# Rescheduling of the last attention unit's softmax normalisation, and the work behind it, among the first steps of the shared feed-forward phase

A Trainium2 kernel in raw Bass, reviewed for correctness before it was run.

## The reference

~~~python
import numpy as np
import jax
import jax.numpy as jnp
def _softmax(x, axis=-1):
    return jax.nn.softmax(x, axis=axis)
def _gelu(x):
    return jax.nn.gelu(x, approximate=True)
def _silu(x):
    return jax.nn.silu(x)
def _sigmoid(x):
    return jax.nn.sigmoid(x)
def _layernorm(x, axis=-1, eps=1e-05):
    m = jnp.mean(x, axis=axis, keepdims=True)
    v = jnp.var(x, axis=axis, keepdims=True)
    return (x - m) / jnp.sqrt(v + eps)
def _scatter_add(tgt, idx, src, axis=0):
    return tgt.at[idx].add(src)
def _segment_sum(src, seg, n):
    return jax.ops.segment_sum(src, seg, n)
kernel_name = 'mk_sandwich_d1_jaxref_r4_3aec03'
def setup_inputs(seed: int=0):
    np.random.seed(seed)
    _w = jnp.asarray
    def _L0_attn_setup():
        import jax, jax.numpy as jnp
        import numpy as np
        import math
        DIM = 512
        NUM_HEADS = 16
        HEAD_DIM = DIM // NUM_HEADS
        LATENT = 128
        B, S = (2, 512)
        def _linear_params(key, d_in, d_out):
            kw, kb = jax.random.split(key)
            W = jax.random.normal(kw, (d_in, d_out), dtype=jnp.float32) * 0.02
            b = jax.random.normal(kb, (d_out,), dtype=jnp.float32) * 0.02
            return (W, b)
        def _rope_pe(seq_len, dim):
            pos = jnp.arange(seq_len, dtype=jnp.float32)[:, None]
            div = jnp.exp(jnp.arange(0, dim, 2, dtype=jnp.float32) * (-math.log(10000.0) / dim))
            pe = jnp.zeros((seq_len, dim), dtype=jnp.float32)
            pe = pe.at[:, 0::2].set(jnp.sin(pos * div))
            pe = pe.at[:, 1::2].set(jnp.cos(pos * div))
            return pe
        key = jax.random.key(seed)
        ks = jax.random.split(key, 9)
        x = jax.random.normal(ks[0], (B, S, DIM), dtype=jnp.float32)
        W_DKV, b_DKV = _linear_params(ks[1], DIM, LATENT)
        W_DQ, b_DQ = _linear_params(ks[2], DIM, LATENT)
        W_UK, b_UK = _linear_params(ks[3], LATENT, DIM)
        W_UV, b_UV = _linear_params(ks[4], LATENT, DIM)
        W_UQ, b_UQ = _linear_params(ks[5], LATENT, DIM)
        W_KR, b_KR = _linear_params(ks[6], DIM, HEAD_DIM)
        W_QR, b_QR = _linear_params(ks[7], DIM, HEAD_DIM)
        W_O, b_O = _linear_params(ks[8], DIM, DIM)
        return dict(x=x, W_DKV=W_DKV, b_DKV=b_DKV, W_DQ=W_DQ, b_DQ=b_DQ, W_UK=W_UK, b_UK=b_UK, W_UV=W_UV, b_UV=b_UV, W_UQ=W_UQ, b_UQ=b_UQ, W_KR=W_KR, b_KR=b_KR, W_QR=W_QR, b_QR=b_QR, W_O=W_O, b_O=b_O)
    _L0_attn_in = _L0_attn_setup()
    def _L0_ffn_setup():
        import jax, jax.numpy as jnp
        import numpy as np
        HIDDEN = 512
        MOE_INTER = 256
        SHARED_INTER = 1024
        N_EXPERTS = 16
        TOP_K = 2
        N_GROUP = 4
        TOPK_GROUP = 2
        NORM_TOPK_PROB = True
        ROUTED_SCALING = 1.0
        def relu2(x):
            r = jax.nn.relu(x)
            return r * r
        def _get_topk_indices(scores, e_bias):
            T, E = scores.shape
            s = scores + e_bias[None, :]
            gsz = E // N_GROUP
            group_scores = jax.lax.top_k(s.reshape(T, N_GROUP, gsz), 2)[0].sum(-1)
            group_idx = jax.lax.top_k(group_scores, TOPK_GROUP)[1]
            group_mask = jnp.zeros((T, N_GROUP), dtype=bool).at[jnp.arange(T)[:, None], group_idx].set(True)
            score_mask = jnp.repeat(group_mask, gsz, axis=1)
            masked = jnp.where(score_mask, s, 0.0)
            topk_indices = jax.lax.top_k(masked, TOP_K)[1]
            return jax.lax.stop_gradient(topk_indices)
        def _router(x_flat, router_weight, e_bias):
            logits = jnp.einsum('th,eh->te', x_flat.astype(jnp.float32), router_weight.astype(jnp.float32))
            scores = jax.nn.sigmoid(logits)
            topk_indices = _get_topk_indices(scores, e_bias)
            topk_weights = jnp.take_along_axis(scores, topk_indices, axis=1)
            if NORM_TOPK_PROB:
                topk_weights = topk_weights / (topk_weights.sum(-1, keepdims=True) + 1e-20)
            return (topk_indices, topk_weights * ROUTED_SCALING)
        key = jax.random.key(seed)
        ks = jax.random.split(key, 6)
        s = 0.02
        hidden_states = jax.random.normal(ks[0], (1, 512, HIDDEN), dtype=jnp.float32)
        router_weight = jax.random.normal(ks[1], (N_EXPERTS, HIDDEN), dtype=jnp.float32) * s
        e_bias = jnp.zeros((N_EXPERTS,), dtype=jnp.float32)
        w_up = jax.random.normal(ks[2], (N_EXPERTS, HIDDEN, MOE_INTER), dtype=jnp.float32) * s
        w_down = jax.random.normal(ks[3], (N_EXPERTS, MOE_INTER, HIDDEN), dtype=jnp.float32) * s
        shared_up = jax.random.normal(ks[4], (HIDDEN, SHARED_INTER), dtype=jnp.float32) * s
        shared_down = jax.random.normal(ks[5], (SHARED_INTER, HIDDEN), dtype=jnp.float32) * s
        return {'hidden_states': hidden_states, 'router_weight': router_weight, 'e_bias': e_bias, 'w_up': w_up, 'w_down': w_down, 'shared_up': shared_up, 'shared_down': shared_down}
    _L0_ffn_in = _L0_ffn_setup()
    _d = {'L0_attn_x': _L0_attn_in['x'], 'L0_attn_W_DKV': _L0_attn_in['W_DKV'], 'L0_attn_b_DKV': _L0_attn_in['b_DKV'], 'L0_attn_W_DQ': _L0_attn_in['W_DQ'], 'L0_attn_b_DQ': _L0_attn_in['b_DQ'], 'L0_attn_W_UK': _L0_attn_in['W_UK'], 'L0_attn_b_UK': _L0_attn_in['b_UK'], 'L0_attn_W_UV': _L0_attn_in['W_UV'], 'L0_attn_b_UV': _L0_attn_in['b_UV'], 'L0_attn_W_UQ': _L0_attn_in['W_UQ'], 'L0_attn_b_UQ': _L0_attn_in['b_UQ'], 'L0_attn_W_KR': _L0_attn_in['W_KR'], 'L0_attn_b_KR': _L0_attn_in['b_KR'], 'L0_attn_W_QR': _L0_attn_in['W_QR'], 'L0_attn_b_QR': _L0_attn_in['b_QR'], 'L0_attn_W_O': _L0_attn_in['W_O'], 'L0_attn_b_O': _L0_attn_in['b_O'], 'L0_ffn_router_weight': _L0_ffn_in['router_weight'], 'L0_ffn_e_bias': _L0_ffn_in['e_bias'], 'L0_ffn_w_up': _L0_ffn_in['w_up'], 'L0_ffn_w_down': _L0_ffn_in['w_down'], 'L0_ffn_shared_up': _L0_ffn_in['shared_up'], 'L0_ffn_shared_down': _L0_ffn_in['shared_down']}
    _x0 = _d['L0_attn_x']
    _d['L0_attn_x'] = jax.random.normal(jax.random.fold_in(jax.random.key(seed), 1), (8, 512, 512), dtype=_x0.dtype)
    del _x0
    return _d
def reference(L0_attn_x, L0_attn_W_DKV, L0_attn_b_DKV, L0_attn_W_DQ, L0_attn_b_DQ, L0_attn_W_UK, L0_attn_b_UK, L0_attn_W_UV, L0_attn_b_UV, L0_attn_W_UQ, L0_attn_b_UQ, L0_attn_W_KR, L0_attn_b_KR, L0_attn_W_QR, L0_attn_b_QR, L0_attn_W_O, L0_attn_b_O, L0_ffn_router_weight, L0_ffn_e_bias, L0_ffn_w_up, L0_ffn_w_down, L0_ffn_shared_up, L0_ffn_shared_down):
    def _L0_attn_ref(x, W_DKV, b_DKV, W_DQ, b_DQ, W_UK, b_UK, W_UV, b_UV, W_UQ, b_UQ, W_KR, b_KR, W_QR, b_QR, W_O, b_O):
        import jax, jax.numpy as jnp
        import numpy as np
        import math
        DIM = 512
        NUM_HEADS = 16
        HEAD_DIM = DIM // NUM_HEADS
        LATENT = 128
        B, S = (2, 512)
        def _linear_params(key, d_in, d_out):
            kw, kb = jax.random.split(key)
            W = jax.random.normal(kw, (d_in, d_out), dtype=jnp.float32) * 0.02
            b = jax.random.normal(kb, (d_out,), dtype=jnp.float32) * 0.02
            return (W, b)
        def _rope_pe(seq_len, dim):
            pos = jnp.arange(seq_len, dtype=jnp.float32)[:, None]
            div = jnp.exp(jnp.arange(0, dim, 2, dtype=jnp.float32) * (-math.log(10000.0) / dim))
            pe = jnp.zeros((seq_len, dim), dtype=jnp.float32)
            pe = pe.at[:, 0::2].set(jnp.sin(pos * div))
            pe = pe.at[:, 1::2].set(jnp.cos(pos * div))
            return pe
        seq_len = x.shape[1]
        c_kv = x @ W_DKV + b_DKV
        c_q = x @ W_DQ + b_DQ
        k_c = c_kv @ W_UK + b_UK
        v_c = c_kv @ W_UV + b_UV
        q_c = c_q @ W_UQ + b_UQ
        pe = _rope_pe(seq_len, HEAD_DIM)[None]
        k_r = (x @ W_KR + b_KR) * pe
        q_r = (x @ W_QR + b_QR) * pe
        def split_heads(t):
            return t.reshape(t.shape[0], t.shape[1], NUM_HEADS, HEAD_DIM).transpose(0, 2, 1, 3)
        k_c, v_c, q_c = (split_heads(k_c), split_heads(v_c), split_heads(q_c))
        k_rb = jnp.broadcast_to(k_r[:, None], (k_r.shape[0], NUM_HEADS, seq_len, HEAD_DIM))
        q_rb = jnp.broadcast_to(q_r[:, None], (q_r.shape[0], NUM_HEADS, seq_len, HEAD_DIM))
        k = jnp.concatenate([k_c, k_rb], axis=-1)
        q = jnp.concatenate([q_c, q_rb], axis=-1)
        scores = jnp.einsum('bhsd,bhtd->bhst', q, k) / math.sqrt(HEAD_DIM)
        attn = jax.nn.softmax(scores, axis=-1)
        ctx = jnp.einsum('bhst,bhtd->bhsd', attn, v_c)
        ctx = ctx.transpose(0, 2, 1, 3).reshape(x.shape[0], seq_len, DIM)
        return ctx @ W_O + b_O
    def _L0_ffn_ref(hidden_states, router_weight, e_bias, w_up, w_down, shared_up, shared_down):
        import jax, jax.numpy as jnp
        import numpy as np
        HIDDEN = 512
        MOE_INTER = 256
        SHARED_INTER = 1024
        N_EXPERTS = 16
        TOP_K = 2
        N_GROUP = 4
        TOPK_GROUP = 2
        NORM_TOPK_PROB = True
        ROUTED_SCALING = 1.0
        def relu2(x):
            r = jax.nn.relu(x)
            return r * r
        def _get_topk_indices(scores, e_bias):
            T, E = scores.shape
            s = scores + e_bias[None, :]
            gsz = E // N_GROUP
            group_scores = jax.lax.top_k(s.reshape(T, N_GROUP, gsz), 2)[0].sum(-1)
            group_idx = jax.lax.top_k(group_scores, TOPK_GROUP)[1]
            group_mask = jnp.zeros((T, N_GROUP), dtype=bool).at[jnp.arange(T)[:, None], group_idx].set(True)
            score_mask = jnp.repeat(group_mask, gsz, axis=1)
            masked = jnp.where(score_mask, s, 0.0)
            topk_indices = jax.lax.top_k(masked, TOP_K)[1]
            return jax.lax.stop_gradient(topk_indices)
        def _router(x_flat, router_weight, e_bias):
            logits = jnp.einsum('th,eh->te', x_flat.astype(jnp.float32), router_weight.astype(jnp.float32))
            scores = jax.nn.sigmoid(logits)
            topk_indices = _get_topk_indices(scores, e_bias)
            topk_weights = jnp.take_along_axis(scores, topk_indices, axis=1)
            if NORM_TOPK_PROB:
                topk_weights = topk_weights / (topk_weights.sum(-1, keepdims=True) + 1e-20)
            return (topk_indices, topk_weights * ROUTED_SCALING)
        orig_shape = hidden_states.shape
        x = hidden_states.reshape(-1, HIDDEN)
        T = x.shape[0]
        topk_indices, topk_weights = _router(x, router_weight, e_bias)
        combine = jnp.zeros((T, N_EXPERTS), dtype=topk_weights.dtype).at[jnp.arange(T)[:, None], topk_indices].add(topk_weights)
        h1 = jnp.einsum('th,ehi->tei', x, w_up)
        a = relu2(h1) * combine[:, :, None]
        routed = jnp.einsum('tei,eih->th', a, w_down)
        shared = relu2(hidden_states @ shared_up) @ shared_down
        return routed.reshape(orig_shape) + shared
    x = L0_attn_x
    x = x + _layernorm(_L0_attn_ref(_layernorm(x, axis=-1), L0_attn_W_DKV, L0_attn_b_DKV, L0_attn_W_DQ, L0_attn_b_DQ, L0_attn_W_UK, L0_attn_b_UK, L0_attn_W_UV, L0_attn_b_UV, L0_attn_W_UQ, L0_attn_b_UQ, L0_attn_W_KR, L0_attn_b_KR, L0_attn_W_QR, L0_attn_b_QR, L0_attn_W_O, L0_attn_b_O), axis=-1)
    x = x + _layernorm(_L0_ffn_ref(_layernorm(x, axis=-1), L0_ffn_router_weight, L0_ffn_e_bias, L0_ffn_w_up, L0_ffn_w_down, L0_ffn_shared_up, L0_ffn_shared_down), axis=-1)
    return x
_drawn_inputs = setup_inputs
def setup_inputs(seed=0):
    import zlib
    import numpy as np
    out = dict(_drawn_inputs(seed))
    spreads = {'L0_ffn_e_bias': (0.0, 0.1)}
    factors = {'L0_attn_W_DQ': 8.0,
     'L0_attn_b_DQ': 8.0,
     'L0_attn_W_UK': 8.0,
     'L0_attn_b_UK': 8.0,
     'L0_attn_W_UQ': 8.0,
     'L0_attn_b_UQ': 8.0,
     'L0_attn_W_KR': 4.116,
     'L0_attn_b_KR': 8.0,
     'L0_attn_W_QR': 3.841,
     'L0_attn_b_QR': 8.0}
    for name, (base, spread) in spreads.items():
        noise = np.random.default_rng([zlib.crc32(name.encode()), seed]).standard_normal(out[name].shape)
        drawn = base * np.exp(spread * noise) if base else spread * noise
        out[name] = jnp.asarray(drawn.astype(out[name].dtype))
    for name, factor in factors.items():
        out[name] = (out[name] * factor).astype(out[name].dtype)
    return out
~~~

## The kernel before

This version passed the check below.

Parts that the change does not touch are left out, as marked.

~~~python
from contextlib import ExitStack
import concourse.bass as bass
from concourse import mybir
F32 = mybir.dt.float32
F32R = mybir.dt.float32r
F16 = mybir.dt.float16
I32 = mybir.dt.int32
ALU = mybir.AluOpType
ACT = mybir.ActivationFunctionType
AX = mybir.AxisListType
P = 128
D = 512
B = 8
S = 512
T = B * S
NT = T // P
H = 16
HD = 32
LAT = 128
E = 16
FI = 256
SI = 1024
NTILE = (2 * T - E) // P + E
NROW = NTILE * P
EPS = 1e-5
SCALE = 1.0 / (HD ** 0.5)
NG = 4
NU = B * NG
NP = 8
RS = 3
FIRST = 4
R = 8
CHUNK = 8
NCHUNK = 2 * NT // CHUNK
HOT = 4
VS = 5
WD = 2 * LAT + 2 * HD
COLS = {"kv": (0, LAT), "q": (LAT, LAT), "r": (2 * LAT, 2 * HD)}
WEIGHTS = 4 * FI + 2 * D
PLACES = [(e_ + 7) % E for e_ in range(E)]
GROUP = [0] * 4 + [1] * 3 + [2] * 2 + [3] * 2 + [4] * 2 + [5] * 3
LAST = NTILE - 1
LATE = [(e_, n) for e_ in range(E) if GROUP[e_] > 3 for n in range(2)]
KINDS = ("n", "y", "h")
ROUNDED, SPLITS = 3, 4
class Box:
    pass
class Waiter:
    def __init__(self, eng):
        self.eng, self.seen = eng, {}
    def wait_ge(self, sem, value):
        if self.seen.get(sem.name, 0) < value:
            self.eng.wait_ge(sem, value)
            self.seen[sem.name] = value
class Steps:
    def __init__(self, sem):
        self.sem, self.n = sem, 0
    def next(self):
        self.n += 1
        return self.sem, 1
class Carve:
    def __init__(self, room):
        self.room, self.at = room, 0
    def __call__(self, shape, dtype=F32):
        size = 1
        for d in shape[1:]:
            size *= d
        a = self.room[0:shape[0], self.at:self.at + size]
        self.at += size
        if dtype != F32:
            a = a.bitcast(dtype)
        if len(shape) == 3:
            a = a.rearrange("p (a b) -> p a b", b=shape[2])
        if len(shape) == 4:
            a = a.rearrange("p (a b c) -> p a b c", b=shape[2], c=shape[3])
        return a
def placer(nc, stack, tag):
    n = [0]
    def place(shape, dtype=F32):
        n[0] += 1
        return stack.enter_context(nc.sbuf_tensor(f"{tag}{n[0]}", shape, dtype))[:]
    return place
def raw(a):
    return a.bitcast(F32) if a.dtype == F32R else a
def thrice(e, out, first, second):
    (ah, al), (bh, bl) = first, second
    for n in range(len(ah)):
        for m, (a, b) in enumerate(((ah, bh), (al, bh), (ah, bl))):
            t = e.matmul(out, a[n], b[n], start=n == 0 and m == 0, stop=n == len(ah) - 1 and m == 2)
    return t
def mixed(a, b):
    out = []
    for i in range(max(len(a), len(b))):
        out += a[i:i + 1] + b[i:i + 1]
    return out
def norm_order(kind, b):
    return ([("stat", kind, b, i) for i in range(4)] + [("aggr", kind, b), ("root", kind, b)]
            + [("scale", kind, b, i) for i in range(4)] + [("residual", b, i) for i in range(4) if kind == "y"])
def half_order(u):
    return [("half", u, "k"), ("half", u, "q"), ("send", u)]
def normalise_order(u):
    return [("total", u), ("invert", u), ("divide", u), ("round", u), ("low", u)]
def after_order(b):
    return ([("project", b, i) for i in range(4)], norm_order("y", b), norm_order("h", b),
            [("turn2", b, k) for k in range(4)] + [("route", b), ("fold", b)])
def before_order(b):
    return ([("turn", b, k) for k in range(4)], [("proj", b, w) for w in ("kv", "q", "r")], [("v", b, i) for i in range(4)])
FIRST_STEP = {
        "rest": (1, 1, 1, 2, 1, 2, 2, 3, 3, 5, 5, 5, 7, 7, 5, 8, 9, 9, 5, 7, 8, 10, 11, 9, 9, 9, 10, 10, 10, 10, 10, 10, 11, 12),
        "prepare": (26,),
        "early": (12, 13, 14, 14, 15, 15, 15, 16, 16, 17, 19, 19, 19, 19, 20, 20, 21, 21, 22, 22, 23, 23, 23, 25, 28, 30),
        "late": (22, 22, 22, 22, 22, 22, 23, 23, 23, 23, 23, 23, 23, 23, 23, 23, 23, 23, 23, 24, 24, 24, 24, 25, 25, 25, 25, 25, 25, 26, 26, 26, 27, 32),
        "weights": (31,), "invert": (33, 33, 33, 34, 35, 35, 35, 35, 37),
        "fetch": (38, 38, 38, 38, 38, 39, 39, 39, 39, 39, 39, 39)}
STEP = {"split up": (5, 17, 17, 25, 26, 26, 36, 40), "split h": (43, 43, 44, 44), "last values0": 9, "total0": 8, "invert0": 9,
        "divide0": 1, "round0": 15, "low0": 15, "k0": 3, "q0": 5, "rows0": 23, "values0": (16, 16, 29),
        "tops0": (2, 4, 6, 6, 6, 8, 9, 12, 15, 15, 15, 16, 16, 16, 16, 16), "last values1": 6, "total1": 6, "invert1": 6,
        "divide1": 6, "round1": 11, "low1": 12, "k1": 6, "q1": 9, "rows1": 21, "values1": (15, 15, 28),
        "tops1": (3, 3, 5, 7, 7, 7, 10, 11, 13, 15, 16, 16, 16, 16, 16, 16), "last values2": 6, "total2": 7, "invert2": 5,
        "divide2": 9, "round2": 18, "low2": 26, "k2": 3, "q2": 1, "rows2": 25, "values2": (14, 22, 28),
        "tops2": (3, 5, 6, 6, 7, 9, 9, 11, 12, 13, 15, 15, 16, 16, 16, 16), "last values3": 5, "total3": 10, "invert3": 9,
        "divide3": 15, "round3": 21, "low3": 20, "k3": 4, "q3": 8, "rows3": 25, "values3": (11, 26, 27),
        "tops3": (3, 3, 5, 7, 7, 7, 9, 10, 12, 13, 14, 15, 16, 16, 16, 16), "turn0": (13, 18, 23, 24), "proj1": (13, 22),
        "r2": 10, "v3": (14, 16, 19, 22), "turn23": (0, 0, 14, 16), "route3": 27, "fold3": 30, "project0": (18, 23, 31, 34),
        "qr0": 7, "qr3": 1, "n3": (7, 8, 12, 17, 19, 19, 27, 28, 31, 36), "h2": (0, 0, 0, 0, 0, 0, 13, 15, 19, 21),
        "y1": (0, 1, 1, 4, 4, 2, 8, 10, 11, 14, 10, 12, 18, 23)}
START_ROOT = 5
START_STEP = {"turn": (3, 5, 7, 9), "tops": (0, 0, 0, 1, 2, 3, 5, 6, 7, 9, 10, 11, 13, 14, 15, 16), "rows": 31, "k": 0, "q": 1}
def queries_first(u):
    return u >= NG and u % NG == 0
def stacked(u):
    return 16 * (8 * (u // RS + 1) - 2 * (u % RS < 2))
def repeated(b):
    return 2 * 16 * (b // 2 + b % 2)
def beside_order(u):
    b, g = u // NG, u % NG
    at = []
    def put(name, items):
        where = START_STEP[name] if u == 0 and name in START_STEP else STEP[f"{name}{g}"]
        at.extend(((32 * u + n, 1), x) for n, x in zip(where if isinstance(where, tuple) else [where] * len(items), items))
    if g == 0 and b:
        at.append(((32 * u, -1), ("again", b - 1)))
    if u == NU - 5:
        at.append(((32 * u, -1), ("early su",)))
    if u == NU - 2:
        at.append(((32 * u, -1), ("early hT",)))
        at.extend(((32 * u + n, 1), ("split up", i)) for i, n in enumerate(STEP["split up"]))
        at.extend(((32 * u + n, 1), ("split h", 0, k)) for k, n in enumerate(STEP["split h"]))
    for step in range(16):
        at.append(((32 * u + 2 * step, 0), ("scores", u) + divmod(step, 4)))
    if u + 1 < NU:
        due = START_STEP["tops"] if u == 0 else STEP[f"tops{g}"]
        for n in range(16):
            at.append(((32 * u + 2 * next(step for step in range(16) if due[step] > n), 2), ("top", u + 1) + divmod(n, 4)))
        put("rows", [("rows", u + 1)])
    put("values", [("values", u, i) for i in range(3)])
    if g >= 3 and b + 1 < B:
        put("qr", [("qr", b + 1, 0)])
    if g == 0 and b:
        put("qr", [("qr", b, 1)])
    if u:
        put("last values", [("values", u - 1, 3), ("keep", u - 1)])
        for x in ("total", "invert", "divide"):
            put(x, [(x, u - 1)])
        wait = 3 if u == NU - 3 else 9 if u == NU - 1 else 0
        for x in ("round", "low"):
            at.append(((32 * u + STEP[f"{x}{g}"] + wait, 1), (x, u - 1)))
    if u + 2 < NU:
        put("k", [("half", u + 2, "k")])
        put("q", [("half", u + 2, "q")])
        at.append(((32 * u + max(STEP[f"k{g}"], STEP[f"q{g}"]), 1), ("send", u + 2)))
    if u == 1:
        at.extend(((32 * u + n, 1), x) for n, x in ((17, ("bias",)), (18, ("split w", "o"))))
    if g == 0:
        if b + 1 < B:
            put("turn", [("turn", b + 1, k) for k in range(4)])
        if b:
            put("project", [("project", b - 1, i) for i in range(4)])
    elif g == 1:
        if b + 1 < B:
            put("proj", [("proj", b + 1, w) for w in ("kv", "q")])
        if b:
            put("y", norm_order("y", b - 1))
    elif g == 2:
        if b + 1 < B:
            put("r", [("proj", b + 1, "r")])
        if b + 2 < B:
            put("r", [("load", b + 2)])
        if b:
            put("h", norm_order("h", b - 1))
    else:
        if b + 1 < B:
            put("v", [("v", b + 1, i) for i in range(4)])
        if b + 2 < B:
            put("n", norm_order("n", b + 2))
        if b:
            put("turn2", [("turn2", b - 1, k) for k in range(4)])
            put("route", [("route", b - 1)])
            put("fold", [("fold", b - 1)])
    return at
def attention_order():
    n0, n1, (turns, projs, vs) = norm_order("n", 0), norm_order("n", 1), before_order(0)
    tops = [("top", 0, j, i) for j in range(4) for i in range(4)]
    out = n0[:6] + [("split w", "d")] + n0[6:] + turns + [("split w", "0")] + n1[:2] + projs[:1] + [("split w", "u")] + n1[2:6]
    out += [projs[2], ("plant", "k"), ("plant low", "k"), projs[1], ("plant rest",), ("split low", "u"), ("plant", "q"), ("plant low", "q")]
    out += half_order(1) + n1[6:] + [("qr", 0, 0), ("qr", 0, 1)] + vs[:2] + tops[:4] + vs[2:] + [("repeat",)] + tops[4:] + [("rows", 0)]
    out += [x for _, x in sorted(sum((beside_order(u) for u in range(NU)), []), key=lambda y: y[0])]
    return out + [("values", NU - 1, 3), ("keep", NU - 1), ("again", B - 1)]
def shared_order(b, step, take):
    fresh = b in (0, FIRST)
    downs, late = ("split down", 2) if b == 0 else ("round down", 1)
    out = []
    for i in range(8):
        out.append(("up", b, i))
        if fresh and i >= late:
            out.append((downs, i - late))
        out += step(i)
    if fresh:
        out += [(downs, i) for i in range(8 - late, 8)]
    if b + 1 < B and b + 1 != FIRST:
        out += [("split h", b + 1, k) for k in range(4)]
    for i in range(4):
        out.append(("down", b, i))
        out += step(8 + i)
        out += take(b, i)
    return out
def first_order():
    at = []
    for name, items in (("rest", sum(after_order(B - 1), [])), ("prepare", [("prepare",)]),
                        ("early", [("choose early", 2)] * 26), ("late", [("choose late", 2)] * 34), ("weights", [("weights", 1)]),
                        ("invert", [("invert rows", n) for n in range(NCHUNK)] + [("index",)]),
                        ("fetch", [("weights", 2)] + [("fetch", i) for i in range(4)] + [("move", i) for i in range(3)]
                         + [("fetch", i) for i in range(4, 7)] + [("weights", 3)])):
        at += zip(FIRST_STEP[name], items)
    beside = [x for _, x in sorted(at, key=lambda y: y[0])]
    due = sorted(n for n, _ in at)
    steps = [0]
    def step(n):
        steps[0] += 1
        more = []
        while due and due[0] < steps[0]:
            due.pop(0)
            more.append(beside.pop(0))
        return more
    out = [("load sd",)] + normalise_order(NU - 1)
    for b in range(FIRST):
        out += shared_order(b, step, lambda b, i: [("store", b, i)])
    return out + beside
OVER = {LAST - 5: [("reload up",)], LAST - 3: [("reload h",), ("reload down",)], LAST - 2: [("round up", i) for i in range(4)],
        LAST - 1: [("split h", FIRST, k) for k in range(4)] + [("round up", 4), ("round up", 5)], LAST: [("round up", 6), ("round up", 7)]}
def experts_order():
    out = []
    for i in range(NTILE + 3):
        if i < NTILE:
            out.append(("e turn", i))
            if i + 7 < NTILE:
                out.append(("fetch", i + 7))
            if i + 3 < NTILE:
                out.append(("move", i + 3))
        if 0 <= i - 2 < NTILE:
            out.append(("e rest", i - 2))
        if 0 <= i - 1 < NTILE:
            out.append(("e up", i - 1))
        if i < len(LATE):
            out.append(("late weights", i))
        if 0 <= i - 2 < NTILE:
            out.append(("e turn2", i - 2))
        if 0 <= i - 3 < NTILE:
            out.append(("e down", i - 3))
        if 0 <= i - 1 < NTILE:
            out.append(("e cast", i - 1))
        out += OVER.get(i - 3, [])
    return out
EARLY = 4 * FIRST
CUTS = [EARLY * n // (B - FIRST) for n in range(B - FIRST + 1)]
BEFORE = {b: list(range(CUTS[b - FIRST], CUTS[b - FIRST + 1])) for b in range(FIRST, B)}
TILES = sum([BEFORE[b] + list(range(4 * b, 4 * b + 4)) for b in range(FIRST, B)], [])
PLACE = {t: n for n, t in enumerate(TILES)}
LOADS = [sum(1 + (t < EARLY) for t in TILES[n % R:n + 1:R]) for n in range(NT)]
def combine_order():
    out = [("gather", n) for n in range(R)] + [("next h",)]
    added, scaled, side = [], [], []
    def settle():
        more = []
        for t in scaled:
            more.append(("finish", t))
            if PLACE[t] + R < NT:
                more.append(("gather", PLACE[t] + R))
        scaled[:] = added
        more += [("rescale", t) for t in added]
        added.clear()
        return more
    def step(n):
        more = settle()
        if side and n < 8 and (n % 2 and n + 2 * len(side) > 7 or n == 6 and len(side) > 1):
            t = side.pop(0)
            more.append(("add", t))
            added.append(t)
        return more
    def take(b, i):
        t = 4 * b + i
        added.append(t)
        if t == NT - 2:
            return [("take", b, i), ("add", t), ("weigh", NT - 1)]
        return [("take", b, i)] * (t < NT - 1) + [("add", t)]
    for b in range(FIRST, B):
        side += BEFORE[b]
        out += shared_order(b, step if b > FIRST else lambda n: step(n if n > 1 else 0), take)
    last = settle()
    return out + last[-1:] + last[:-1] + settle()
FILLS = ("turn", "proj", "half", "v", "total", "project", "turn2", "route", "fold", "bias")
class Sems:
    def __init__(self, make):
        many = lambda name, n: [make(f"{name}{i}") for i in range(n)]
        self.x0 = many("x0_in", 4)
        self.x, self.ident, self.w1, self.w1b, self.w2, self.w3 = (make(n) for n in (
            "x_in", "ident_in", "w1_in", "w1b_in", "w2_in", "w3_in"))
        self.KR, self.stack = many("KR_in", 2), many("stack_in", RS)
        self.QR, self.w_hi, self.w_lo = many("QR_in", 2), make("w_high"), make("w_low")
        self.xn_hi, self.c_hi, self.cx_hi, self.cx_lo = make("xn_high"), make("c_high"), make("ctx_high"), make("ctx_low")
        self.x2, self.x1s, self.h2s, self.hTs = make("x2_in"), make("x1_out"), make("h_out"), make("hT_out")
        self.full, self.free = many("ms_full", 2), many("ms_free", 2)
        self.set, self.small, self.rope = make("pool_set"), make("dve_step"), make("rope_done")
        self.var = {k: make(f"var_{k}") for k in KINDS}
        self.off = {k: make(f"off_{k}") for k in KINDS}
        self.root = make("root_step")
        self.dT = make("dT_done")
        self.apart, self.apart_lo, self.plant_hi = (make(n) for n in ("apart_full", "apart_low", "plant_high"))
        self.scaled = {k: make(f"scaled_{k}") for k in KINDS}
        self.x1, self.hi = make("x1_done"), make("kq_high")
        self.top, self.max, self.rows = make("top_full"), make("max_done"), make("max_rows_step")
        self.score, self.exp, self.acc, self.pv = make("score_full"), make("exp_done"), make("acc_done"), make("pv_done")
        self.kept, self.rden, self.cx = make("ctx_kept"), make("rden_done"), make("ctx_done")
        self.su, self.sd, self.hT = make("su_in"), make("sd_in"), make("hT_in")
        self.su_hi, self.su_lo, self.sd_hi, self.sd_lo = (make(n) for n in ("su_high", "su_low", "sd_high", "sd_low"))
        self.h_hi, self.h_lo = make("h_high"), make("h_low")
        self.up, self.relu, self.aT_hi, self.sq, self.aT_lo = (make(n) for n in ("up_full", "relu_done", "aT_high", "sq_done", "aT_low"))
        self.dn, self.so, self.sos = make("dn_full"), make("so_done"), many("sh_out", 2)
        self.ew, self.tok, self.cc = many("ew_in", 6), make("tok_in"), make("cc_in")
        self.sig, self.A, self.totals, self.choice = (make(n) for n in ("sig_done", "A_done", "totals_full", "choose_step"))
        self.te, self.prefix, self.slots = make("te_done"), make("prefix_done"), make("slots_done")
        self.pair, self.inv, self.idx = make("pair_done"), make("inv_done"), make("idx_done")
        self.ht, self.hx, self.yps = many("ht_in", 4), many("hx_in", 4), many("yp_out", OUT)
        self.hTt, self.eu, self.ear, self.eav, self.eT2, self.eaT, self.ed, self.yo = (make(n) for n in (
            "hTt_done", "eu_full", "e_relu", "e_square", "eT2_full", "eaT_low", "ed_full", "yo_done"))
        self.eaT_hi = make("eaT_high")
        self.su2, self.sd2 = many("su2_in", 4), make("sd2_in")
        self.su2_hi, self.sd2_hi = make("su2_high"), make("sd2_high")
        self.cs2 = make("cs2_out")
        self.cg, self.cin, self.cs = many("cg_in", R), many("cx_in", R), many("cs_out", R)
        self.add, self.cve, self.sqrt, self.coff, self.cn, self.co = (make(n) for n in (
            "add_done", "c_var", "c_sqrt", "c_off", "c_scaled", "c_out"))
def attention_room(K, tile):
    K.xt = tile([P, 4, D])
    K.wdl = tile([P, 4, WD], F32R)
    K.wdh = tile([P, 4, WD], F32R)
    K.ch = tile([P, 2, S], F32R)
    K.cl = tile([P, 2, S], F32R)
    K.wul = tile([P, 3, D], F32R)
    K.wuh = tile([P, 3, D], F32R)
    K.KR = tile([P, 2, 4, S], F32R)
    K.pe = tile([2 * HD, S])
    K.pt = tile([P, NP, S])
    stacks = tile([P, RS, 2, 4, S], F32R)
    K.Kc, K.Qc = ([stacks[:, (z + 1) % RS, n] for z in range(RS)] for n in range(2))
    K.kq = tile([P, 4, S], F32R)
    K.krx = tile([P, 2, S], F32R)
    K.QR = tile([P, 2, S], F32R)
    K.v = tile([P, VS, 4, P])
    K.xnT = tile([P, 4, S], F32R)
    K.cxl = tile([P, NG, S], F32R)
    K.wol = tile([P, 4, D], F32R)
    K.acc = tile([P, 4, S])
    K.rden = tile([P, S])
    K.krq = K.rden[0:2 * HD, :]
    K.woh = tile([P, 4, D], F32R)
    K.cxh = tile([P, NG, S], F32R)
    K.bo = tile([P, D])
    K.rwT = tile([P, 4, HD])
    K.fold = tile([P, E])
    K.bdkv = tile([P, 1])
    K.bdq = tile([P, 1])
    K.br = tile([2 * HD, 1])
    K.buk = tile([P, NG])
    K.buq = tile([P, NG])
    K.buv = tile([P, NG])
    K.ones = tile([P, HD])
    K.mhalf = tile([P, 4])
    K.dr = tile([P, S // HD])
    K.stats = {"n": tile([P, 4, 6])}
    K.mv = {"n": tile([P, 4, 2])}
    K.nw = {"n": tile([P, 5, 4])}
    both = tile([P, 2, 4, 6]), tile([P, 2, 4, 2]), tile([P, 2, 5, 4])
    for n, kind in enumerate("yh"):
        K.stats[kind], K.mv[kind], K.nw[kind] = (t[:, n] for t in both)
    K.mx = tile([P, 4, HD])
    K.mt = tile([P, 4, HD])
    K.yb = tile([P, 4, D])
    K.xb = tile([P, 4, D])
    K.kqs = [K.yb.bitcast(F32R) if u == 1 else K.kq for u in range(NU)]
    K.parts = K.xb[:, 0, :]
    K.w0, K.w0h, K.w0l = K.yb[:, 3, 0:2 * P], K.cxh[:, 0, 0:2 * P], K.cxh[:, 1, 0:2 * P]
    K.b0 = tile([P, 2])
    K.picks = K.acc[0:4, :, :]
def shared_room(K, tile):
    K.xnl = tile([P, 4, D], F32R)
    K.wd = tile([P, 4, WD])
    tile([P, 4 * WD + 4 * S])
    K.wu = tile([P, 3, D])
    tile([P, 3 * D + (8 + NP + 1 + 8 * RS + 4 + 2 + 2 + VS) * S])
    K.hs = tile([P, 4, S])
    K.cx = tile([P, NG, S])
    K.wo = tile([P, 4, D])
def ffn_room(K, tile):
    K.su = tile([P, 4, SI])
    K.fhT = tile([P, 2, 4, S])
    K.far = tile([P, 2, S])
    K.fso = tile([P, 2, D])
    K.sd = tile([P, 8, D])
    K.faT = tile([P, 8, S])
    K.w = tile([P, E, WEIGHTS])
    K.te = tile([1, NTILE + 1], I32)
    K.sl1 = tile([P, NT], I32)
    K.sl2 = tile([P, NT], I32)
    K.g1 = tile([P, NT])
    K.g2 = tile([P, NT])
    K.tok = tile([P, NT])
    K.row = tile([P, P])
    K.count = tile([P, NTILE])
    K.slots = [(tile([P, NT]), tile([P, NT])) for _ in range(2)]
# ... lines 431 to 464 left out
def choose_room(K):
# ... lines 466 to 474 left out
    K.cst = tile([P, E])
    K.low, K.upp = tile([P, 4, 4]), tile([P, 4, 4])
    K.k128 = tile([P, NT])
    K.tid = tile([P, NTILE + 1])
# ... lines 479 to 484 left out
HOME = (3, 4, 6, 7, 0)
OUT = len(HOME)
# ... lines 487 to 503 left out
def tensor_program(e, K, Z):
    w = Waiter(e)
    SC, MX, MS, CT = K.SC, K.MX, K.MS, K.CT
# ... lines 507 to 528 left out
    def proj(b, what):
# ... lines 530 to 533 left out
        for k in range(4):
            if b == 0 and k >= 2:
                w.wait_ge(Z.apart_lo, k - 1)
            else:
                drained("turn", b, k)
            high, low = K.xnT[:, k, :].rearrange("p (i s) -> p i s", s=P), K.xnl[:, :, k * P:(k + 1) * P]
            weight = [t[:, k, at:at + n] for t in (K.wdh, K.wdl)]
            e.matmul(out, weight[0], high, start=k == 0, stop=False)
            e.matmul(out, weight[1], high, start=False, stop=False)
            t = e.matmul(out, weight[0], low, start=False, stop=k == 3)
        t.then_inc(*end("proj", b, what))
    def v(b, i):
# ... lines 546 to 598 left out
    def values(u, i):
# ... lines 600 to 608 left out
        t.then_inc(Z.pv, 1)
    def total(u):
        bank = begin("total", u)
        w.wait_ge(Z.set, 1)
        for j in range(4):
            w.wait_ge(Z.acc, 12 * u + 8 + j + 1)
            t = e.matmul(bank[HD * j:HD * j + HD, :], K.ones[:], K.acc[:, j, :], start=True, stop=True)
        t.then_inc(*end("total", u))
    def project(b, i):
        bank = begin("project", b, i)
# ... lines 619 to 641 left out
    def up(b, i):
# ... lines 643 to 663 left out
        t.then_inc(Z.up, 1)
    def down(b, i):
        n = 4 * b + i
        bank = K.DN[n % 2]
# ... lines 668 to 694 left out
    def choose(n):
        nonlocal late
        if late == n:
            totals()
        late += 1
    late = 0
    def spread(m):
        z = m % HOT
# ... lines 703 to 747 left out
    stages = {"turn": turn, "proj": proj, "v": v, "half": half, "plant": plant, "bias": bias, "top": top, "scores": scores,
              "values": values, "total": total, "project": project, "turn2": turn2, "route": route, "fold": fold, "up": up,
              "down": down, "choose late": lambda n: choose(0), "invert rows": spread, "e up": e_up, "e turn2": e_turn2,
              "e down": e_down}
    for name, *at in K.order:
        if name in stages:
            stages[name](*at)
def vector_program(e, K, Z):
# ... lines 756 to 758 left out
    MS = K.MS
# ... lines 760 to 786 left out
    def split_w(what):
        given, high, low, n = {"d": (K.wd, K.wdh, K.wdl, 0), "0": (K.w0, K.w0h, K.w0l, 1), "u": (K.wu, K.wuh, K.wul, 2),
                               "o": (K.wo, K.woh, K.wol, 3)}[what]
        if what == "d":
# ... lines 791 to 793 left out
        else:
            w.wait_ge(Z.w_hi, n)
        e.tensor_tensor(low, given, high, ALU.subtract).then_inc(Z.w_lo, 1)
    def root(kind, b):
        if (kind, b) != ("n", 0):
# ... lines 799 to 887 left out
    def rows(u):
# ... lines 889 to 898 left out
        t.then_inc(Z.rows, 1)
    def invert(u):
        bank = begin("total", u)
        if u:
            w.wait_ge(Z.cx, u)
            w.wait_ge(Z.rope, 3 * min(1 + max(u // NG, (u + 2) // NG), B) if u >= 2 else 3)
        e.transpose(K.rden, bank[:]).then_inc(Z.dT, 1)
        w.wait_ge(Z.dT, u + 1)
        e.reciprocal(K.dr, K.rden[:, 0:S:HD]).then_inc(*end("total", u))
        m = K.fill["total", u]
        w.wait_ge(Z.free[m % 2], m // 2 + 1)
        e.transpose(K.rden, K.dr.unsqueeze(2).broadcast_to([P, S // HD, HD])).then_inc(Z.rden, 1)
    def low(u):
        g = u % NG
        w.wait_ge(Z.cx_hi, u + 1)
# ... lines 914 to 946 left out
    def split_down(k):
        w.wait_ge(Z.sd_hi, k + 1)
        e.tensor_tensor(K.sdl[:, k, :], K.sd[:, k, :], K.sdh[:, k, :], ALU.subtract).then_inc(Z.sd_lo, 1)
    def up(b, i):
        n = 8 * b + i
# ... lines 952 to 963 left out
    def choose():
# ... lines 965 to 1003 left out
        yield
        e.tensor_tensor(e4, e4, K.low.unsqueeze(1).broadcast_to(s44), ALU.mult).then_inc(*choice.next())
        yield
        chained()
# ... lines 1008 to 1060 left out
    def place():
# ... lines 1062 to 1147 left out
        for (q, r), sl in zip(K.slots, (K.sl1, K.sl2)):
# ... lines 1149 to 1177 left out
            w.wait_ge(Z.slots, 1)
    run = {"early": choose(), "late": place()}
    def advance(which, n):
        for _ in range(n):
# ... lines 1182 to 1280 left out
    def finish(t):
# ... lines 1282 to 1293 left out
        e.tensor_tensor(K.x1[:, z, :], K.x1[:, z, :], K.sh[:, z, :], ALU.add).then_inc(Z.co, 1)
    stages = {"stat": stat, "aggr": aggr, "root": root, "split low": split_w,
              "split w": lambda what: what == "u" or split_w(what), "plant low": plant_low, "turn": turn, "low": low, "proj": proj, "half": half, "bias": bias, "top": top, "rows": rows, "invert": invert,
              "project": project, "fold": fold, "split h": split_h, "split up": split_up, "split down": split_down, "up": up,
              "choose early": lambda n: advance("early", n), "choose late": lambda n: advance("late", n), "invert rows": spread,
              "index": index, "e turn": e_turn, "e rest": e_rest, "e up": e_up, "e turn2": e_turn2, "weigh": weigh, "add": add, "rescale": rescale, "finish": finish}
    for name, *at in K.order:
        if name in stages:
            stages[name](*at)
def scalar_program(e, K, Z, ins):
    w = Waiter(e)
    MS = K.MS
# ... lines 1306 to 1365 left out
    def half(u, what):
        g = u % NG
        n, bias_ = (0, K.buk) if what == "k" else (1, K.buq)
        bank = begin("half", u, what)
        last = 0 if u == 2 else u - 1
        if u > 1:
            w.wait_ge(Z.stack[last % RS], stacked(last))
        if u == 2:
            w.wait_ge(Z.apart_lo, 14)
# ... lines 1375 to 1482 left out
    def sig():
# ... lines 1484 to 1489 left out
        e.activation(K.sc, K.lg[:], ACT.Sigmoid).then_inc(Z.sig, 1)
    early = [0]
    def choose(n):
        if early[0] == 0:
            sig()
        early[0] += 1
    def e_up(i):
        z = i % 2
# ... lines 1498 to 1545 left out
    def finish(t):
# ... lines 1547 to 1554 left out
        e.activation(K.sh[:, z, :], K.sh[:, z, :], ACT.Identity, bias=K.crw[:, z, 3, 0:1],
                     scale=K.crw[:, z, 4, 0:1]).then_inc(Z.cn, 1)
    stages = {"split w": split_w, "round": round_, "scale": scale, "turn": turn, "proj": proj, "v": v, "half": half, "plant": plant, "plant rest": plant_rest, "repeat": repeat, "scores": scores, "keep": keep,
              "turn2": turn2, "route": route, "split h": split_h, "split up": split_up, "round up": round_up,
              "round down": round_down, "up": up, "store": store, "choose early": choose, "late weights": late_weights, "e up": e_up, "e cast": e_cast, "e turn2": e_turn2,
              "e down": e_down, "take": take, "rescale": rescale, "finish": finish}
    for name, *at in K.order:
        if name in stages:
            stages[name](*at)
def gpsimd_program(e, K, Z, ins):
# ... lines 1565 to 1591 left out
    def scores(u, i, j):
# ... lines 1593 to 1598 left out
        elif u:
            m = K.fill["total", u - 1]
            w.wait_ge(Z.full[m % 2], m // 2 + 1)
        else:
            w.wait_ge(Z.set, 9)
        a = K.pt[:, (n - 4) % NP, :] if i == 1 else K.acc[:, j, :]
        e.tensor_tensor(K.acc[:, j, :], a, K.pt[:, n % NP, :], ALU.add).then_inc(Z.acc, 1)
    def divide(u):
        g = u % NG
        w.wait_ge(Z.kept, u + 1)
# ... lines 1609 to 1641 left out
    def split_down(k):
        w.wait_ge(Z.sd, 16)
        w.wait_ge(Z.score, 16 * NU)
        w.wait_ge(Z.pv, 4 * NU)
# ... lines 1646 to 1648 left out
        w.wait_ge(Z.max, 16 * NU)
        e.tensor_copy(K.sdh[:, k, :], K.sd[:, k, :]).then_inc(Z.sd_hi, 1)
    early = [0]
    def choose(n):
        if early[0] == 0:
            m = K.fill["fold", B - 1]
            w.wait_ge(Z.free[m % 2], m // 2 + 1)
# ... lines 1656 to 1658 left out
            e.memset(K.onesf, 1.0).then_inc(Z.set, 1)
        early[0] += 1
    def fetch(i):
        if i < 4:
# ... lines 1663 to 1677 left out
    def gather(n):
# ... lines 1679 to 1685 left out
        e.indirect_dma_start(K.yc[:, z, :], None, K.yp_d, bass.IndirectOffsetOnAxis(K.sl2[:, t:t + 1], 0)).then_inc(Z.cg[z], 16)
    stages = {"plant": plant, "scores": scores, "divide": divide, "root": root, "residual": residual, "split down": split_down, "choose early": choose,
              "fetch": fetch, "weights": weights, "gather": gather}
    for name, *at in K.order:
        if name in stages:
            stages[name](*at)
def sync_program(e, K, Z, ins):
# ... lines 1693 to 1719 left out
    e.dma_start(K.fold[:], ins["c_fold"]).then_inc(Z.w3, 16)
    def load(b):
        filled("proj", b - 1, "r")
        e.dma_start(K.xt[:], x_d[b]).then_inc(Z.x, 16)
# ... lines 1724 to 1797 left out
    def load_sd():
        w.wait_ge(Z.score, 16 * NU)
        e.dma_start(K.sd[:], w_("L0_ffn_shared_down")).then_inc(Z.sd, 16)
    w_ = lambda n: ins[n].rearrange("(k p) n -> p k n", p=P)
    def next_h(b):
# ... lines 1803 to 1831 left out
    def e_down(i):
        w.wait_ge(Z.yo, i + 1)
        e.dma_start(K.ypv[i], K.eyo[i % OUT]).then_inc(Z.yps[i % OUT], 16)
    def prepare():
        weights(0)
        e.dma_start(K.tok, ins["c_tok"]).then_inc(Z.tok, 16)
        e.dma_start(K.row, ins["c_row"].partition_broadcast(P)).then_inc(Z.tok, 16)
        e.dma_start(K.count, ins["c_tid"][0:NTILE].partition_broadcast(P)).then_inc(Z.tok, 16)
    early = [0]
    def choose(n):
        if early[0] == 0:
            over()
            e.dma_start(K.eb, ins["L0_ffn_e_bias"].partition_broadcast(P)).then_inc(Z.cc, 16)
            e.dma_start(K.tri, ins["c_tri"]).then_inc(Z.cc, 16)
            e.dma_start(K.cst, ins["c_desc"].partition_broadcast(P)).then_inc(Z.cc, 16)
            e.dma_start(K.low, ins["c_low"].rearrange("a b -> (a b)").partition_broadcast(P).rearrange("p (a b) -> p a b", b=4)).then_inc(Z.cc, 16)
            e.dma_start(K.upp, ins["c_upp"].rearrange("a b -> (a b)").partition_broadcast(P).rearrange("p (a b) -> p a b", b=4)).then_inc(Z.cc, 16)
            e.dma_start(K.k128, ins["c_k128"].partition_broadcast(P)).then_inc(Z.cc, 16)
            e.dma_start(K.tid, ins["c_tid"].partition_broadcast(P)).then_inc(Z.cc, 16)
        early[0] += 1
    def reload_up():
        w.wait_ge(Z.ed, 64 + max(e_ for e_ in range(E) if PLACES[e_] < 2))
# ... lines 1854 to 1875 left out
    def finish(t):
# ... lines 1877 to 1880 left out
        e.dma_start(K.outv[t][:, cut], K.x1[:, z, cut]).then_inc(Z.cs[z], 16)
    stages = {"load": load, "proj": proj, "qr": qr, "plant": plant, "plant low": plant_low, "send": send, "again": again, "residual": residual, "scale": scale, "turn2": turn2, "early su": early_su,
              "early hT": early_hT, "load sd": load_sd, "split h": split_h, "weights": weights, "prepare": prepare, "move": move, "e down": e_down,
              "choose early": choose, "reload up": reload_up, "reload h": reload_h,
              "reload down": reload_down, "next h": lambda: next_h(FIRST), "gather": gather, "finish": finish}
    for name, *at in K.order:
        if name in stages:
# ... lines 1888 to 1890 left out
def program(nc, ins, out):
    dram = lambda n, shape: nc.dram_tensor(n, shape, F32).ap()
    K = Box()
# ... lines 1894 to 1902 left out
    with ExitStack() as ctx:
        sb = lambda n, s: ctx.enter_context(nc.sbuf_tensor(n, s, F32))
        K.ident = sb("ident", [P, P])
        K.lg = sb("lg", [P, NT, E])
        banks = [ctx.enter_context(nc.psum_tensor(f"bank{i}", [P, S], F32)) for i in range(8)]
# ... lines 1908 to 1914 left out
        Z = Sems(lambda name: ctx.enter_context(nc.semaphore(name)))
# ... lines 1916 to 1931 left out
_INS = ["L0_attn_x", "L0_attn_W_DKV", "L0_attn_b_DKV", "L0_attn_W_DQ", "L0_attn_b_DQ", "L0_attn_W_UK", "L0_attn_b_UK",
# ... lines 1933 to 1935 left out
def _constants():
# ... lines 1937 to 1944 left out
    return {
# ... lines 1946 to 1955 left out
        "c_fold": np.tile(np.eye(HD, E, dtype=np.float32), (4, 1)),
        "c_tid": np.arange(NTILE + 1).astype(np.float32),
    }
def kernel(**inputs):
# ... lines 1960 to 1974 left out
    for n, a in given.items():
        arrays[f"in_{n}"] = a
        aps[n] = nc.dram_tensor(f"in_{n}", a.shape, mybir.dt.from_np(a.dtype), kind="ExternalInput").ap()
    out = nc.dram_tensor("out_0", (B, S, D), F32, kind="ExternalOutput").ap()
# ... lines 1979 to 1982 left out
~~~

## The change

The last attention unit's normalisation used to run as a block before the first shared feed-forward matmuls, so the tensor engine waited on the row sums. The change spreads its five stages over the first three shared up-projection steps, so that `up(0,0)` and `up(0,1)` fill the wait. The rest of the last batch's post-attention work moves two steps later, and the first expert-choice steps move with it. The split of the shared down weights starts one step earlier.

~~~diff
--- before.py
+++ after.py
@@ -97,19 +97,18 @@
     return ([("stat", kind, b, i) for i in range(4)] + [("aggr", kind, b), ("root", kind, b)]
             + [("scale", kind, b, i) for i in range(4)] + [("residual", b, i) for i in range(4) if kind == "y"])
 def half_order(u):
     return [("half", u, "k"), ("half", u, "q"), ("send", u)]
-def normalise_order(u):
-    return [("total", u), ("invert", u), ("divide", u), ("round", u), ("low", u)]
 def after_order(b):
     return ([("project", b, i) for i in range(4)], norm_order("y", b), norm_order("h", b),
             [("turn2", b, k) for k in range(4)] + [("route", b), ("fold", b)])
 def before_order(b):
     return ([("turn", b, k) for k in range(4)], [("proj", b, w) for w in ("kv", "q", "r")], [("v", b, i) for i in range(4)])
 FIRST_STEP = {
-        "rest": (1, 1, 1, 2, 1, 2, 2, 3, 3, 5, 5, 5, 7, 7, 5, 8, 9, 9, 5, 7, 8, 10, 11, 9, 9, 9, 10, 10, 10, 10, 10, 10, 11, 12),
+        "last": (0, 1, 1, 2, 2),
+        "rest": (3, 3, 3, 4, 3, 4, 4, 5, 5, 7, 7, 7, 9, 9, 7, 10, 11, 11, 7, 9, 10, 12, 13, 11, 11, 11, 12, 12, 12, 12, 12, 12, 13, 14),
         "prepare": (26,),
-        "early": (12, 13, 14, 14, 15, 15, 15, 16, 16, 17, 19, 19, 19, 19, 20, 20, 21, 21, 22, 22, 23, 23, 23, 25, 28, 30),
+        "early": (14, 14, 15, 15, 15, 16, 16, 16, 17, 17, 19, 19, 19, 19, 20, 20, 21, 21, 22, 22, 23, 23, 23, 25, 28, 30),
         "late": (22, 22, 22, 22, 22, 22, 23, 23, 23, 23, 23, 23, 23, 23, 23, 23, 23, 23, 23, 24, 24, 24, 24, 25, 25, 25, 25, 25, 25, 26, 26, 26, 27, 32),
         "weights": (31,), "invert": (33, 33, 33, 34, 35, 35, 35, 35, 37),
         "fetch": (38, 38, 38, 38, 38, 39, 39, 39, 39, 39, 39, 39)}
 STEP = {"split up": (5, 17, 17, 25, 26, 26, 36, 40), "split h": (43, 43, 44, 44), "last values0": 9, "total0": 8, "invert0": 9,
@@ -207,9 +206,9 @@
     out += [x for _, x in sorted(sum((beside_order(u) for u in range(NU)), []), key=lambda y: y[0])]
     return out + [("values", NU - 1, 3), ("keep", NU - 1), ("again", B - 1)]
 def shared_order(b, step, take):
     fresh = b in (0, FIRST)
-    downs, late = ("split down", 2) if b == 0 else ("round down", 1)
+    downs, late = ("split down", 1) if b == 0 else ("round down", 1)
     out = []
     for i in range(8):
         out.append(("up", b, i))
         if fresh and i >= late:
@@ -225,9 +224,9 @@
         out += take(b, i)
     return out
 def first_order():
     at = []
-    for name, items in (("rest", sum(after_order(B - 1), [])), ("prepare", [("prepare",)]),
+    for name, items in (("last", [(x, NU - 1) for x in ("invert", "total", "divide", "round", "low")]), ("rest", sum(after_order(B - 1), [])), ("prepare", [("prepare",)]),
                         ("early", [("choose early", 2)] * 26), ("late", [("choose late", 2)] * 34), ("weights", [("weights", 1)]),
                         ("invert", [("invert rows", n) for n in range(NCHUNK)] + [("index",)]),
                         ("fetch", [("weights", 2)] + [("fetch", i) for i in range(4)] + [("move", i) for i in range(3)]
                          + [("fetch", i) for i in range(4, 7)] + [("weights", 3)])):
@@ -241,9 +240,9 @@
         while due and due[0] < steps[0]:
             due.pop(0)
             more.append(beside.pop(0))
         return more
-    out = [("load sd",)] + normalise_order(NU - 1)
+    out = [("load sd",)]
     for b in range(FIRST):
         out += shared_order(b, step, lambda b, i: [("store", b, i)])
     return out + beside
 OVER = {LAST - 5: [("reload up",)], LAST - 3: [("reload h",), ("reload down",)], LAST - 2: [("round up", i) for i in range(4)],
~~~

## The check

The check is the build for the chip, then a run in the instruction-level simulator with its race detector on. The run must end, and the outputs must be finite and agree with the reference within bounds. The ways it can end:

A. it passes
B. a data race: two accesses to the same memory (SBUF, PSUM or DRAM) that nothing orders, a PSUM bank conflict among them
C. a semaphore race: a wait that different increments can meet, or an increment or clear that is not ordered with a wait and can change what the wait sees
D. deadlock or hang: instructions wait on each other for ever, whether the build finds the cycle, the simulator stops, or the run times out
E. NaN or inf turns up in an output or on the way
F. wrong values: finite, but they differ from the reference by more than the check allows
G. a read of memory that was never written or still holds another tile's data, or an access out of bounds
H. the build refuses the kernel: no space, an operand or instruction that the hardware rules do not allow, or a check of the builder such as low-precision accumulation
I. the chip stops the program with an error

## The review, before the run

The change edits only the global order list. Each engine filters that list by its own stages, so instructions, addresses and wait values stay as they were. What can break is a cycle between in-order engines, or an ordering that existed only because normalisation came first.

**List construction.** `"last"` has five steps for five items, and `"rest"` has 34 for 34 (4+14+10+6), every value raised by exactly 2. `"early"` still has 26. `sorted` is stable and `due` uses the same keys, so items and steps stay paired. With `late` = 1, `split down` 0..6 follow `up` 1..7, and `range(8 - late, 8)` adds number 7. All eight are emitted once.

**Listing `invert` before `total`.** They run on different engines (vector and tensor). Only `total` is in `FILLS`, and it still comes after batch 6's `fold` and before batch 7's `project`. Fill numbers, MS bank parity and the full/free counts are therefore unchanged.

**New engine orders**
- Tensor: up00, up01, total, up02, up03, project.
- Vector: up00, invert, up01, split0, up02, split1, low.
- GpSimd: split0, divide, split1.
- Scalar: up00, up01, up02, round.

**Deadlock.**
- `invert` waits for `total`, which needs the acc counts 12·31+9..12 and a free MS bank. Those come from GpSimd's `scores` and older fill consumers, all earlier in their streams.
- `divide` waits for `kept` and `rden`. `keep` precedes up00 on scalar, and `invert` precedes split0 on vector.
- `split_down(0)` on GpSimd now precedes `divide`. Its visible waits are `Z.sd`, `Z.score`, `Z.pv` and `Z.max`, and none depends on `divide`. Three lines there are not shown; a wait on the last unit's cx semaphores would close a cycle.
- `round` follows scalar up02. That needs tensor up02 (after `total`) and vector's work on up00, which precedes `invert`.
- `low` waits for `cx_hi` 32, and nothing before it on vector needs `low`. No cycle is found in what is visible.

**Normalisation buffers.** `rden` is guarded by `w.wait_ge(Z.cx, u)` and the rope wait. `cx`/`cxl`, `cxh` and `acc` keep their producer waits. `project` still follows `low` through the cx semaphores.

**Carve overlaps, in floats per partition**
- `sd` is 10240–14336, over `KR` and `pe`. `load_sd` still waits for `score` at 16·NU.
- `far` is 8192–9216, over `wuh`, whose last use is `half(31)` in unit 29.
- `faT` is 14336–18432, exactly `pt`. This place deserves the least trust.

`pt` is read by tensor's `values` and by GpSimd's adds into `acc`. Before the change, scalar's `round` and vector's `invert` implied `Z.acc` = 12·NU before any `up` stage wrote there. Now up00 can write first, so an explicit acc wait is needed in the bodies not shown. GpSimd's `split_down` spells out `pv`, which `divide`'s wait on `kept` already implied. That shows a habit of stating overlay waits by reader rather than relying on order, and it makes an acc wait in `up` likely. It is not proof.

**sdh.** A contiguous 4096-float `sdh` over `acc` or `rden` would also cover `wol` or `woh`, which `project` still needed after the split in the old order. Moving the split ahead of `divide` is therefore unlikely to hit either.

**PSUM.** `up(0,0)` before `total` loses the implied exp completion. `values(31,3)` must already wait for all of `pt`, which covers the score banks. `total` never implied `kept`, so any reuse of the context bank was already guarded.

**Later steps.** Fold at 14 still precedes the first choose at 14. `prepare` at 26 stays far behind the shifted rest, and the relative order inside `rest` is unchanged.

**Numerics.** The same operations run on the same operands, so values change only if a race exists.

Chances: A 57%, B 27%, C 2%, D 8%, E 1%, F 2%, G 2%, H 1%, I 0%.

Forecast: A.

## The result

The version deadlocked.

~~~text
DeadlockException: Deadlock detected!
simulate(): machine quiescent with 40 timeline(s) still parked — deadlock:
  core 0 I-13551: parked on SemWait { wait: SyncWait { sync_type: semaphore, id: 172, ant_name: Some("sq_done"), wait_mode: sem_ge_imm, wait_value: Some(9), wait_reg: None }, receive_overhead_ns: 11 }
  core 0 I-19059: parked on SemWait { wait: SyncWait { sync_type: semaphore, id: 139, ant_name: Some("off_h"), wait_mode: sem_ge_imm, wait_value: Some(16), wait_reg: None }, receive_overhead_ns: 4 }
  core 0 I-23293: parked on SemWait { wait: SyncWait { sync_type: semaphore, id: 136, ant_name: Some("var_h"), wait_mode: sem_ge_imm, wait_value: Some(32), wait_reg: None }, receive_overhead_ns: 8 }
  core 0 I-24410: parked on SemWait { wait: SyncWait { sync_type: semaphore, id: 147, ant_name: Some("scaled_h"), wait_mode: sem_ge_imm, wait_value: Some(32), wait_reg: None }, receive_overhead_ns: 0 }
  core 0 I-5378: parked on DeviceAcquire { device: Engine { engine: PE, component: WAIT_STAGE }, role: OTHER, parts: DeviceParts { mask: 65535, mode: 0 } }
  core 0 I-5378: parked on SemWait { wait: SyncWait { sync_type: semaphore, id: 147, ant_name: Some("scaled_h"), wait_mode: sem_ge_imm, wait_value: Some(29), wait_reg: None }, receive_overhead_ns: 29 }
  core 0 I-5380: parked on DeviceAcquire { device: Engine { engine: PE, component: WAIT_STAGE }, role: OTHER, parts: DeviceParts { mask: 65535, mode: 0 } }
  core 0 I-5382: parked on DeviceAcquire { device: Engine { engine: PE, component: WAIT_STAGE }, role: OTHER, parts: DeviceParts { mask: 65535, mode: 0 } }
  core 0 I-5384: parked on DeviceAcquire { device: Engine { engine: PE, component: WAIT_STAGE }, role: OTHER, parts: DeviceParts { mask: 65535, mode: 0 } }
  core 0 I-5386: parked on DeviceAcquire { device: Engine { engine: PE, component: WAIT_STAGE }, role: OTHER, parts: DeviceParts { mask: 65535, mode: 0 } }
  core 0 I-5387: parked on DeviceAcquire { device: Engine { engine: PE, component: WAIT_STAGE }, role: OTHER, parts: DeviceParts { mask: 65535, mode: 0 } }
  core 0 I-5388: parked on DeviceAcquire { device: Engine { engine: PE, component: WAIT_STAGE }, role: OTHER, parts: DeviceParts { mask: 65535, mode: 0 } }
  core 0 I-5389: parked on DeviceAcquire { device: Engine { engine: PE, component: WAIT_STAGE }, role: OTHER, parts: DeviceParts { mask: 65535, mode: 0 } }
  core 0 I-5
~~~

## The repair

A later version passed the same check. Against the failing version:

~~~diff
--- before.py
+++ after.py
@@ -99,21 +99,21 @@
 def half_order(u):
     return [("half", u, "k"), ("half", u, "q"), ("send", u)]
 def after_order(b):
     return ([("project", b, i) for i in range(4)], norm_order("y", b), norm_order("h", b),
             [("turn2", b, k) for k in range(4)] + [("route", b), ("fold", b)])
 def before_order(b):
     return ([("turn", b, k) for k in range(4)], [("proj", b, w) for w in ("kv", "q", "r")], [("v", b, i) for i in range(4)])
 FIRST_STEP = {
         "last": (0, 1, 1, 2, 2),
-        "rest": (3, 3, 3, 4, 3, 4, 4, 5, 5, 7, 7, 7, 9, 9, 7, 10, 11, 11, 7, 9, 10, 12, 13, 11, 11, 11, 12, 12, 12, 12, 12, 12, 13, 14),
+        "rest": (3, 3, 3, 4, 3, 4, 4, 5, 5, 6, 6, 6, 7, 7, 6, 8, 9, 9, 6, 7, 9, 10, 11, 10, 10, 10, 11, 11, 11, 11, 11, 11, 11, 12),
         "prepare": (26,),
-        "early": (14, 14, 15, 15, 15, 16, 16, 16, 17, 17, 19, 19, 19, 19, 20, 20, 21, 21, 22, 22, 23, 23, 23, 25, 28, 30),
+        "early": (12, 13, 14, 14, 15, 15, 15, 16, 16, 17, 19, 19, 19, 19, 20, 20, 21, 21, 22, 22, 23, 23, 23, 25, 28, 30),
         "late": (22, 22, 22, 22, 22, 22, 23, 23, 23, 23, 23, 23, 23, 23, 23, 23, 23, 23, 23, 24, 24, 24, 24, 25, 25, 25, 25, 25, 25, 26, 26, 26, 27, 32),
         "weights": (31,), "invert": (33, 33, 33, 34, 35, 35, 35, 35, 37),
         "fetch": (38, 38, 38, 38, 38, 39, 39, 39, 39, 39, 39, 39)}
 STEP = {"split up": (5, 17, 17, 25, 26, 26, 36, 40), "split h": (43, 43, 44, 44), "last values0": 9, "total0": 8, "invert0": 9,
         "divide0": 1, "round0": 15, "low0": 15, "k0": 3, "q0": 5, "rows0": 23, "values0": (16, 16, 29),
         "tops0": (2, 4, 6, 6, 6, 8, 9, 12, 15, 15, 15, 16, 16, 16, 16, 16), "last values1": 6, "total1": 6, "invert1": 6,
         "divide1": 6, "round1": 11, "low1": 12, "k1": 6, "q1": 9, "rows1": 21, "values1": (15, 15, 28),
         "tops1": (3, 3, 5, 7, 7, 7, 10, 11, 13, 15, 16, 16, 16, 16, 16, 16), "last values2": 6, "total2": 7, "invert2": 5,
         "divide2": 9, "round2": 18, "low2": 26, "k2": 3, "q2": 1, "rows2": 25, "values2": (14, 22, 28),
~~~

## Why

The fault is the `"rest"` tuple, with every value raised by 2. It spreads the last batch's `h` normalisation across the boundary between shared batch 0 and shared batch 1.

**Where the values land.** `shared_order` calls `step` 12 times per batch: 8 after `up`, 4 after `down`. An item with value d is emitted at call d+1 (`while due and due[0] < steps[0]`). So 11 falls after `down(0,3)`, 12 after `up(1,0)` and 13 after `up(1,1)`. By position in `after_order(B - 1)`:

- Before: `stat h` 5, 7, 8, 10; `aggr h` 11; `root h` 9; `scale h` 9, 9, 10, 10; `turn2` 10. All precede `up(1,0)`.
- After: `stat h` 7, 9, 10, 12; `aggr h` 13; `root h` 11; `scale h` 11, 11, 12, 12; `turn2` 12.

In the list, `scale` already stood ahead of `aggr`. That was harmless while no stage shared by vector and scalar lay between them. Now `up(1,0)` lies there, and both engines run it.

**Code order per engine after the change**
- Scalar: `scale(h,7,0)`, then `up(1,0)`.
- Vector: `up(1,0)`, then `stat(h,7,3)`, then `aggr(h,7)`.
- GpSimd: `root(h,7)`, with no `up` stage.
- Tensor: `up(1,0)`, then `turn2(7,0)`.

**The cycle, against the message**
1. Vector, in `up(1,0)` (n = 8·1+0 = 8), waits for `sq_done` ≥ 9. The ninth increment comes from scalar's own `up(1,0)`.
2. Scalar has not reached that. It is at the earlier `scale(h,7,0)`, waiting for `off_h` ≥ 16, which is 2 per batch over 8 batches.
3. GpSimd's `root(h,7)` would supply it, but waits for `var_h` ≥ 32, which is 4 per batch over 8.
4. `var_h` comes from vector's `aggr(h,7)`, which stands behind vector's `up(1,0)`.

The two `scaled_h` waits are victims. PE waits for 29 = 4·7+1, the first `h` tile of batch 7, in `turn2`. The remaining wait for 32 fits sync's `scale` stage.

The message names an engine only for PE, and most of the bodies of `up`, `aggr`, `root` and `scale` is not shown, so the other assignments are inferred:
- Only vector and scalar, besides tensor, have an `up` stage.
- The earlier version passed with vector's `root` ahead of its `aggr`. So the `var_h` waiter is GpSimd's `root`.
- Scalar has `scale`, so it waits on `off_h`. That leaves the `sq_done` wait to vector and its increment to scalar.

The printed list is cut off, but these waits already close a cycle.

**The repair.** Its new `"rest"` puts `stat h` at 6, 7, 9, 10, `aggr h` at 11, `root h` at 10, `scale h` at 10, 10, 11, 11 and `turn2` at 11. All of them again precede `up(1,0)`. Vector reaches `aggr` without needing scalar's next `up`, so the cycle is removed, not hidden.

The values that matter for this cycle are the last `stat h` and `aggr h`, set against the first `scale h`. Lowering those two alone to at most 11 should break it (not run). The earlier `y` values, `residual` and `route` do not touch it. `fold` moves from 14 to 12, and `"early"` returns to its old tuple beside it; neither takes part in the cycle.

`"last"`, with `invert` listed before `total`, and `("split down", 1)` are the same in the version that passes. They are not the fault.

## On a chip

It would hang on a chip as well: each engine in the cycle waits on a semaphore whose increment stands behind a blocked wait in another in-order stream. The Trainium skill's PSUM page says the ScalarE, VectorE and GpSimdE queues are strict FIFO, and its "Debugging Trainium Hangs" page lists an unsatisfiable set of semaphore waits as a cause of a kernel hang, so the run would be expected to end in an execution timeout.

## The review in hindsight

The step that went wrong is under "Later steps": "Fold at 14 still precedes the first choose at 14. `prepare` at 26 stays far behind the shifted rest, and the relative order inside `rest` is unchanged." It was assumed that a uniform shift of 2 keeps every order that matters. Beyond `project`, the order of `rest` against the `up` and `down` stages, which do not shift, was never worked out.

The Deadlock section traced only the five `"last"` stages and `split_down(0)`. The "New engine orders" stop at `project`, `low`, `split1` and `round`, so the 30 moved items after the four `project` were never placed against the `up` stages.

The visible code was enough to raise the alarm. With 12 calls per batch, the values 12 and 13 lie behind `up(1,0)` and `up(1,1)`. Pairing the tuple with `norm_order("h", b)` gives `aggr` 13 against `scale` 11, a consumer listed ahead of its producer. Writing out the two streams then shows scalar with `scale(h,7,0)` before `up(1,0)`, and vector with `up(1,0)` before `aggr(h,7)`. The exact semaphore inside `up` is in a body left out, but both stage tables carry `up`, and the review itself reasoned that scalar's `up` depends on vector's earlier work. The cycle needs the other direction, vector's `up` waiting for scalar's, which the printed lines do not show and which had to be asked.

The place it trusted least, `faT` over `pt`, was not the fault. The repaired version keeps that early `up(0,0)` and passes. Its checks on fill parity, the emission of `split down`, and `invert` before `total` hold.

## What to carry to other kernels

When a schedule table is shifted by a constant, place every moved item again against the stages that did not move, above all at a loop or batch boundary. Look for pairs where the consumer is listed ahead of its producer on another engine: such a pair deadlocks when, ahead of the producer, its engine must wait, directly or through other engines, for something that the consumer's engine issues after the consumer. Write out each engine's in-order stream for the whole moved group, not only for the newly added part, and follow each wait to the stage that must supply it.
